# A change to a kernel

A Trainium2 kernel in raw Bass. Each change is traced through the code before it is run; then its result is given, and at the end why.

## The inputs

From the reference program:

~~~python
kernel_name = 'mk_adj_ffn_d1_adj_r2_20ecc3'
~~~

The reference program's inputs, by name, type and shape:

~~~text
x: float32 [128, 128, 128]
adj: float32 [128, 128, 128]
L0_gnn_e_weight: float32 [128, 128]
L0_gnn_Wx: float32 [128, 128]
L0_gnn_Wh: float32 [128, 128]
L0_gnn_b: float32 [128]
L0_ffn_gate_w: float32 [128, 16]
L0_ffn_gate_b: float32 [16]
L0_ffn_w1: float32 [16, 128, 256]
L0_ffn_b1: float32 [16, 256]
L0_ffn_w2: float32 [16, 256, 128]
L0_ffn_b2: float32 [16, 128]
L0_ffn_gamma: float32 [128]
L0_ffn_beta: float32 [128]
~~~

## The kernel

This version passes the check below. Parts that the changes do not touch are left out, as marked.

~~~python
from contextlib import ExitStack
import concourse.bass as bass
from concourse import mybir
F32 = mybir.dt.float32
BF16 = mybir.dt.bfloat16
I32 = mybir.dt.int32
U32 = mybir.dt.uint32
ALU = mybir.AluOpType
ACT = mybir.ActivationFunctionType
AX_X = mybir.AxisListType.X
P = 128
GROUPS = 2
NB = P // GROUPS
QUAD = 4
NQ = NB // QUAD
SPQ = 8
# ... lines 17 to 27 stand in the diff
        ps_agg = bank[0:2]
# ... lines 29 to 69 stand in the diff
        s_const = sem("s_const")
        s_prep = sem("s_prep")
        s_prepe = sem("s_prepe")
        s_bn = sem("s_bn")
        s_st = sem("s_st")
        s_pc = sem("s_pc")
        s_xs = sem("s_xs")
        s_m1 = sem("s_m1")
        s_ae = sem("s_ae")
        s_rn = sem("s_rn")
        s_th = sem("s_th")
        s_ht = sem("s_ht")
        s_x1 = sem("s_x1")
        s_b2 = sem("s_b2")
        s_v2 = sem("s_v2")
        s_pr = sem("s_pr")
        s_r2 = sem("s_r2")
        s_keep = sem("s_keep")
        s_xt = sem("s_xt")
        s_xe = sem("s_xe")
        s_lg = sem("s_lg")
        s_l1 = sem("s_l1")
        s_l2 = sem("s_l2")
# ... lines 93 to 105 stand in the diff
            body(first)
            if last - first > 1:
                with eng.Fori(first + 1, last) as J:
                    body(J)
        @block.sync
        def _(sp):
            for dst, src in ((eW_sb[:, :], eW), (Wx_sb[:, :], Wx), (Wh_sb[:, :], Wh),
                             (gw_sb[:, :], gate_w), (bcol[:, :], b.rearrange("(u o) -> u o", o=1)),
                             (gb_bc[:, :], gate_b.rearrange("(o e) -> o e", o=1).broadcast_to([P, NE]))):
                sp.dma_start(dst, src).then_inc(s_w, 16)
            def quad(J, u, Q):
                if not (isinstance(Q, int) and Q < UN):
                    sp.wait_ge(s_m1, Q - UN + 1)
                xv = xq[:, u, :].rearrange("p (b d) -> p b d", b=QUAD)
                av = aq[:, u, :].rearrange("p (b d) -> p b d", b=QUAD)
                sp.dma_start(xv, x_bt[:, bass.ds(QUAD * Q, QUAD), :]).then_inc(s_ld[u], 16)
                sp.dma_start(av, a_bt[:, bass.ds(QUAD * Q, QUAD), :]).then_inc(s_ld[u], 16)
            def tiles(u, TQ, g, q):
                if not (isinstance(TQ, int) and TQ < UN):
                    sp.wait_ge(s_x1, TQ - UN + 1)
                for tp in range(2):
                    dst = x2r[tp * NB:(tp + 1) * NB, u, :].rearrange("p (i d) -> p i d", i=QUAD)
                    sp.dma_start(dst, x_tb[tp, g, :, bass.ds(QUAD * q, QUAD), :]).then_inc(s_x2[u], 16)
            def b1(J):
# ... lines 130 to 143 stand in the diff
            g = nc.gpsimd
            g.memset(ident[:, :], 0.0).then_inc(s_pc, 1)
            g.memset(mhalf[:, :], -0.5)
            g.memset(eps_ln[:, :], LN_EPS)
            pool.wait_ge(s_pc, 1)
            g.affine_select(out=ident[:, :], in_=ident[:, :], compare_op=ALU.not_equal, fill=1.0, base=0,
# ... lines 150 to 157 stand in the diff
                g.tensor_scalar(sc[:, 0, :], nrm[:, h, :], GNN_EPS, None, ALU.max).then_inc(s_pc, 1)
                pool.wait_ge(s_pc, c + 1)
                g.tensor_tensor(sc[:, 2, :], sc[:, 0, :], sc[:, 1, :], ALU.mult).then_inc(s_pc, 1)
                pool.wait_ge(s_pc, c + 2)
                g.tensor_tensor(sc[:, 3, :], sc[:, 0, :], sc[:, 2, :], ALU.mult).then_inc(s_pc, 1)
                pool.wait_ge(s_pc, c + 3)
                g.tensor_tensor(sc[:, 4, :], sc[:, 3, :], mhalf[:, :], ALU.pow).then_inc(s_pc, 1)
                pool.wait_ge(s_pc, c + 4)
                if not (isinstance(Q, int) and Q < 2):
                    pool.wait_ge(s_m1, Q - 1)
                g.tensor_tensor(xs[:, h, :].rearrange("p (b d) -> p b d", b=QUAD),
                                xq[:, u, :].rearrange("p (b d) -> p b d", b=QUAD),
                                sc[:, 4, :].rearrange("p (b o) -> p b o", o=1).broadcast_to([P, QUAD, P]),
# ... lines 171 to 177 stand in the diff
                g.tensor_tensor(ve2[:, h, :], mvs[:, h, :, 1], eps_ln[:, :], ALU.add).then_inc(s_pr, 1)
                pool.wait_ge(s_pr, TQ + 1)
                g.tensor_tensor(rs2[:, bass.ds(QUAD * TQ, QUAD)], ve2[:, h, :], mhalf[:, :],
                                ALU.pow).then_inc(s_r2, 1)
                pool.wait_ge(s_ix, TQ + 1)
                g.tensor_copy(top_v[:, bass.ds(QUAD * TQ, QUAD), :], mx8[:, h, :, 0:2])
                g.tensor_copy(top_i[:, bass.ds(QUAD * TQ, QUAD), :], ix8[:, h, :, 0:2]).then_inc(s_kt, 1)
            def b1(J):
                for u in range(UN):
                    scale(u, UN * J + u)
            loop(pool, 0, NQ // UN, b1)
            def b2(J):
                for u in range(UN):
                    if not (isinstance(J, int) and J == 0 and u == 0):
                        keep((u + 1) % 2, UN * J + u - 1)
                    scale(u, NQ + UN * J + u)
# ... lines 194 to 200 left out
        def _(pe):
            mm = nc.tensor.matmul
            pe.wait_ge(s_w, 16 * 6)
            pe.wait_ge(s_const, 1)
            mm(bank[7][:, 0:P], eW_sb[:, :], center[:, :], start=True, stop=True).then_inc(s_prep, 1)
            pe.wait_ge(s_prepe, 1)
            mm(bank[7][:, P:2 * P], eWcT[:, :], Wx_sb[:, :], start=True, stop=True)
            mm(bank[7][:, 2 * P:2 * P + NE], center[:, :], gw_sb[:, :], start=True, stop=True).then_inc(s_prep, 1)
            pe.wait_ge(s_prepe, 2)
            def agg(u, Q, j):
                if j == 0:
                    pe.wait_ge(s_xs, Q + 1)
                    if not (isinstance(Q, int) and Q < 2):
                        pe.wait_ge(s_ae, Q - 1)
# ... lines 215 to 240 left out
            def steps(RQ, fresh, h_tile, TQ, agg_u, aggQ):
# ... lines 242 to 244 left out
                i = mm(bankr[:, :], Ec[:, :], AX[:, bass.ds(SPQ * RQ, SPQ), :], start=True, stop=True,
                       skip_group_check=True)
                if fresh:
                    i.then_inc(s_rn, 1)
                for k in range(SPQ):
                    S = SPQ * RQ + k
                    if not (fresh and k == 0):
                        pe.wait_ge(s_th, S)
                        prev = HT[:, (u_of[0] + (0 if k else 1)) % 2, ((k - 1) % SPQ) * NB:((k - 1) % SPQ + 1) * NB]
                        mm(bankr[:, k * NB:(k + 1) * NB], Wh_sb[:, :], prev, start=False, stop=True,
                           skip_group_check=True).then_inc(s_rn, 1)
# ... lines 256 to 265 left out
            def b1(J):
# ... lines 267 to 270 left out
            pe.wait_ge(s_ae, NQ)
            def b2(J):
# ... lines 273 to 280 left out
            pe.wait_ge(s_ae, 2 * NQ)
# ... lines 282 to 291 left out
        def _(act):
            a = nc.scalar.activation
            act.wait_ge(s_prep, 1)
            nc.scalar.copy(eWcT[:, :], bank[7][:, 0:P]).then_inc(s_prepe, 1)
            act.wait_ge(s_prep, 2)
            nc.scalar.copy(Ec[:, :], bank[7][:, P:2 * P])
            nc.scalar.copy(gwc[:, :], bank[7][:, 2 * P:2 * P + NE]).then_inc(s_prepe, 1)
            def agg_out(u, Q, g, q):
                act.wait_ge(s_m1, Q + 1)
                nc.scalar.copy(AX[:, g * P:(g + 1) * P, bass.ds(QUAD * q, QUAD)],
                               ps_agg[u % 2][:, :].rearrange("p (b t) -> p t b", b=QUAD)).then_inc(s_ae, 1)
            def x1T_out(h, TQ):
# ... lines 304 to 306 left out
                nc.scalar.copy(x1T[:, h, :], ps_xt[:, :]).then_inc(s_xe, 1)
            def steps(u, RQ, TQ, aggu, aggQ, aggq):
                for k in range(SPQ):
# ... lines 310 to 313 left out
                    a(HT[:, u % 2, k * NB:(k + 1) * NB], ps_rnn[u % 2][:, k * NB:(k + 1) * NB], ACT.Tanh,
                      bias=bcol[:, :]).then_inc(s_th, 1)
# ... lines 316 to 319 left out
            def b1(J):
# ... lines 321 to 323 left out
            def b2(J):
# ... lines 325 to 336 left out
        def _(dve):
            v = nc.vector
            def stats(u, Q):
                n = Q + 1
                h = u % 2
                dve.wait_ge(s_ld[u], (Q - u) * 8 + 32)
                if not (isinstance(Q, int) and Q < 2):
                    dve.wait_ge(s_xs, Q - 1)
# ... lines 345 to 352 left out
            def tile_a(u, h, TQ):
# ... lines 354 to 358 left out
                v.tensor_tensor(x1s[:, h, :], ps_ht[:, :], x2r[:, u, :], ALU.add).then_inc(s_x1, 1)
# ... lines 360 to 370 left out
            def tile_c(u, h, TQ):
                dve.wait_ge(s_lg, TQ + 1)
                dve.wait_ge(s_r2, TQ + 1)
                v.tensor_tensor(lgs[:, h, :, :], ps_lg[:, 0:QUAD * NE].rearrange("p (i e) -> p i e", i=QUAD),
                                rs2[:, bass.ds(QUAD * TQ, QUAD)].rearrange("p (i o) -> p i o", o=1)
                                .broadcast_to([P, QUAD, NE]), ALU.mult).then_inc(s_l1, 1)
                dve.wait_ge(s_l1, TQ + 1)
                v.tensor_tensor(lgs[:, h, :, :], lgs[:, h, :, :],
                                gb_bc[:, :].rearrange("p (o e) -> p o e", o=1).broadcast_to([P, QUAD, NE]),
                                ALU.add).then_inc(s_l2, 1)
# ... lines 381 to 390 left out
            def b1(J):
# ... lines 392 to 395 left out
            def b2(J):
                for u in range(UN):
# ... lines 398 to 402 left out
                    stats(u, NQ + UN * J + u)
                    if not start:
                        tile_c(*t)
            loop(dve, 0, NQ // UN, b2)
            def b3(J):
                for u in range(UN):
                    t = (u - 1) % UN, (u + 1) % 2, NQ + UN * J + u - 1
                    tile_a(*t)
                    tile_b(*t)
                    tile_c(*t)
            loop(dve, 0, NQ // UN, b3)
            t = UN - 1, 1, 2 * NQ - 1
            tile_a(*t)
# ... lines 416 to 574 stand in the diff
    import numpy as _np
    import concourse.bacc as _bacc
    from concourse import mybir as _mybir
    from concourse.bass_utils import run_bass_kernel_spmd as _run
    nc = _bacc.Bacc("TRN2", target_bir_lowering=False, num_devices=1)
    arrays, args = {}, []
    for name in _INS:
        a = _np.ascontiguousarray(inputs[name])
        arrays[f"in_{name}_dram"] = a
        args.append(nc.dram_tensor(f"in_{name}_dram", a.shape, _mybir.dt.from_np(a.dtype), kind="ExternalInput").ap())
    args.append(nc.dram_tensor("out_0_dram", inputs['x'].shape, F32, kind="ExternalOutput").ap())
    build(nc, *args)
    r = _run(nc, [arrays], core_ids=[0])
    return r.results[0]["out_0_dram"]
~~~

## The check

Each version is built for the chip and then run in the instruction-level simulator with its race detector on. The run must end, and the outputs must be finite and agree with the reference within bounds. A version can fail by a data race, a semaphore race, a deadlock, NaN or inf, wrong values, a read of memory that it has not written, or a refusal by the build. The simulator fills memory that was never written with NaN and refuses most reads of bytes that still belong to an earlier tile. The race detector takes semaphore waits and drains, with what follows from them, as order. Queue order serves between TensorE's matmuls and transposes, except in the row-tile case below; on another engine it does not order a compute instruction's write after an earlier compute instruction's read, whatever the distance. It also counts as data races, when nothing orders them, two engines on one PSUM bank and 32-partition quadrant, reads included; two matmuls from different row tiles of one tiling mode into one bank and quadrant; and two Pool instructions in which different Q7 cores both read or both write the same 16 partitions, the cores being counted from each operand's start partition. A wait on an engine's compute instruction covers its earlier compute instructions. Most reads of SBUF or PSUM bytes last written under another tensor's name are refused, padding included.

## Change 1, to the kernel above

~~~diff
--- before.py
+++ after.py
@@ -17,11 +17,21 @@
 UN = 4
 GNN_EPS = 1e-7
 LN_EPS = 1e-5
+C_RSTD, C_NMR, C_W1, C_W2, C_POS2, C_TOKEN = range(P, P + 6)
+W_A = P + 6
+W_B = W_A + P
+NOWHERE = 1 << 16
 def build(nc, x, adj, eW, Wx, Wh, b, gate_w, gate_b, w1, b1, w2, b2, gamma, beta, out):
     NE, _, F = w1.shape
+    NBLK = P + NE
+    NQUAD = NBLK // QUAD
+    NIT = NBLK + 8
     with ExitStack() as ctx:
         def sb(name, shape, dt=F32):
             return ctx.enter_context(nc.sbuf_tensor(name, shape, dt))
+        front = ExitStack()
+        def fsb(name, shape, dt=F32):
+            return front.enter_context(nc.sbuf_tensor(name, shape, dt))
         def sem(name):
             return ctx.enter_context(nc.semaphore(name))
         bank = [ctx.enter_context(nc.psum_tensor(f"bank{i}", [P, 512], F32)) for i in range(8)]
@@ -29,41 +39,42 @@
         ps_rnn = bank[2:4]
         ps_ht, ps_xt, ps_lg = bank[4], bank[5], bank[6]
         ident = sb("ident", [P, P])
-        center = sb("center", [P, P])
-        eW_sb = sb("eW_sb", [P, P])
-        Wx_sb = sb("Wx_sb", [P, P])
-        Wh_sb = sb("Wh_sb", [P, P])
-        bcol = sb("bcol", [P, 1])
-        gw_sb = sb("gw_sb", [P, NE])
-        gb_bc = sb("gb_bc", [P, NE])
-        eWcT = sb("eWcT", [P, P])
-        Ec = sb("Ec", [P, P])
-        gwc = sb("gwc", [P, NE])
         mhalf = sb("mhalf", [P, QUAD])
         eps_ln = sb("eps_ln", [P, QUAD])
-        xq = sb("xq", [P, UN, QUAD * P])
-        aq = sb("aq", [P, UN, QUAD * P])
-        xs = sb("xs", [P, 2, QUAD * P])
-        AX = sb("AX", [P, GROUPS * P, NB])
-        HT = sb("HT", [P, 2, QUAD * P])
-        x2r = sb("x2r", [P, UN, QUAD * P])
-        x1s = sb("x1s", [P, 2, QUAD * P])
-        x1T = sb("x1T", [P, 2, QUAD * P])
-        R0 = sb("R0", [P, P, P])
-        bnb = sb("bnb", [P, 2, QUAD, 6])
-        mv = sb("mv", [P, 2, QUAD, 2])
-        nrm = sb("nrm", [P, 2, QUAD])
-        sc = sb("sc", [P, 5, QUAD])
-        bnb2 = sb("bnb2", [P, 2, QUAD, 6])
+        rows = sb("rows", [P, P, W_A])
         mv2 = sb("mv2", [P, P, 2])
         rs2 = sb("rs2", [P, P])
-        ve2 = sb("ve2", [P, 2, QUAD])
-        lgs = sb("lgs", [P, 2, QUAD, NE])
-        mvs = sb("mvs", [P, 2, QUAD, 2])
-        mx8 = sb("mx8", [P, 2, QUAD, 8])
-        ix8 = sb("ix8", [P, 2, QUAD, 8], U32)
         top_v = sb("top_v", [P, P, 2])
         top_i = sb("top_i", [P, P, 2])
+        filler = sb("filler", [P, W_B])
+        center = fsb("center", [P, P])
+        eW_sb = fsb("eW_sb", [P, P])
+        Wx_sb = fsb("Wx_sb", [P, P])
+        Wh_sb = fsb("Wh_sb", [P, P])
+        bcol = fsb("bcol", [P, 1])
+        gw_sb = fsb("gw_sb", [P, NE])
+        gb_bc = fsb("gb_bc", [P, NE])
+        eWcT = fsb("eWcT", [P, P])
+        Ec = fsb("Ec", [P, P])
+        gwc = fsb("gwc", [P, NE])
+        xq = fsb("xq", [P, UN, QUAD * P])
+        aq = fsb("aq", [P, UN, QUAD * P])
+        xs = fsb("xs", [P, 2, QUAD * P])
+        AX = fsb("AX", [P, GROUPS * P, NB])
+        HT = fsb("HT", [P, 2, QUAD * P])
+        x2r = fsb("x2r", [P, UN, QUAD * P])
+        x1s = fsb("x1s", [P, 2, QUAD * P])
+        x1T = fsb("x1T", [P, 2, QUAD * P])
+        bnb = fsb("bnb", [P, 2, QUAD, 6])
+        mv = fsb("mv", [P, 2, QUAD, 2])
+        nrm = fsb("nrm", [P, 2, QUAD])
+        sc = fsb("sc", [P, 5, QUAD])
+        bnb2 = fsb("bnb2", [P, 2, QUAD, 6])
+        ve2 = fsb("ve2", [P, 2, QUAD])
+        lgs = fsb("lgs", [P, 2, QUAD, NE])
+        mvs = fsb("mvs", [P, 2, QUAD, 2])
+        mx8 = fsb("mx8", [P, 2, QUAD, 8])
+        ix8 = fsb("ix8", [P, 2, QUAD, 8], U32)
         s_ld = [sem(f"s_ld{i}") for i in range(UN)]
         s_x2 = [sem(f"s_x2{i}") for i in range(UN)]
         s_w = sem("s_w")
@@ -93,13 +104,17 @@
         s_mx = sem("s_mx")
         s_ix = sem("s_ix")
         s_kt = sem("s_kt")
+        s_fill = sem("s_fill")
+        s_fv = sem("s_fv")
+        dram_a = nc.dram_tensor("rows_by_first", [NBLK * P, W_A], F32)
+        dram_b = nc.dram_tensor("rows_by_second", [NBLK * P, W_B], F32)
         x_bt = x.rearrange("b l d -> l b d")
         a_bt = adj.rearrange("b l m -> l b m")
         x_tb = x.rearrange("(g b) (i two) d -> two g b i d", g=GROUPS, two=2)
         o_tb = out.rearrange("(g b) (i two) d -> two g b i d", g=GROUPS, two=2)
-        front = ExitStack()
         block = front.enter_context(nc.Block())
         def hold(eng, semaphore, value):
+            value = value if isinstance(value, int) else eng.to_reg(value)
             eng.wait_ge(s_const, 1)
             eng.wait_ge(semaphore, value)
         def loop(eng, first, last, body):
@@ -130,14 +145,24 @@
                 for u in range(UN):
                     quad(J, u, UN * J + u)
             loop(sp, 0, NQ // UN, b1)
+            def fill(J):
+                n = NBLK // 8
+                for dram, w in ((dram_a, W_A), (dram_b, W_B)):
+                    sp.dma_start(dram.ap().rearrange("(i p) w -> p i w", p=P)[:, bass.ds(n * J, n), :],
+                                 filler[:, 0:w].rearrange("p (o w) -> p o w", o=1).broadcast_to([P, n, w])
+                                 ).then_inc(s_fill, 16)
             def b2(J):
                 for u in range(UN):
                     quad(J, u, NQ + UN * J + u)
                     tiles(u, UN * J + u, 0, UN * J + u)
+                if isinstance(J, int):
+                    sp.wait_ge(s_fv, 1)
+                fill(J)
             loop(sp, 0, NQ // UN, b2)
             def b3(J):
                 for u in range(UN):
                     tiles(u, NQ + UN * J + u, 1, UN * J + u)
+                fill(J + 4)
             loop(sp, 0, NQ // UN, b3)
         @block.gpsimd
         def _(pool):
@@ -150,8 +175,12 @@
                             pattern=[[-1, P]], channel_multiplier=1).then_inc(s_pc, 1)
             pool.wait_ge(s_pc, 2)
             g.tensor_scalar(center[:, :], ident[:, :], -1.0 / P, None, ALU.add).then_inc(s_const, 1)
+            g.memset(filler[:, :], 0.0).then_inc(s_pc, 1)
+            pool.wait_ge(s_pc, 3)
+            g.iota(filler[:, C_POS2:C_TOKEN + 1].bitcast(I32), [[0, 2]], base=NOWHERE,
+                   channel_multiplier=1).then_inc(s_fv, 1)
             def scale(u, Q):
-                c = 2 + 4 * Q
+                c = 3 + 4 * Q
                 pool.wait_ge(s_st, Q + 1)
                 h = u % 2
                 g.tensor_tensor(sc[:, 1, :], mv[:, h, :, 1], eps_ln[:, :], ALU.add)
@@ -171,7 +200,7 @@
                                 ALU.mult).then_inc(s_xs, 1)
             def keep(h, TQ):
                 pool.wait_ge(s_x1, TQ + 1)
-                g.tensor_copy(R0[:, bass.ds(QUAD * TQ, QUAD), :],
+                g.tensor_copy(rows[:, bass.ds(QUAD * TQ, QUAD), 0:P],
                               x1s[:, h, :].rearrange("p (i d) -> p i d", i=QUAD)).then_inc(s_keep, 1)
                 pool.wait_ge(s_v2, TQ + 1)
                 g.tensor_copy(mv2[:, bass.ds(QUAD * TQ, QUAD), :], mvs[:, h, :, :])
@@ -416,159 +445,430 @@
             tile_b(*t)
             tile_c(*t)
         front.close()
-        W1 = AX[:, 80:144, :].rearrange("p a b -> p (a b)").rearrange("p (e f) -> p e f", e=NE)
-        W2 = AX[:, 144:208, :].rearrange("p a b -> p (a b)").rearrange("p (e c f) -> p e c f", e=NE, c=2)
-        b1c = sb("b1c", [P, NE, 2])
-        b2r = sb("b2r", [1, NE * P])
-        ones = sb("ones", [1, P])
+        W1b = sb("W1b", [P, NE, F + 2])
+        W2 = sb("W2", [P, NE, 2, P])
+        b2k = sb("b2k", [P, P])
+        b2hi = sb("b2hi", [P, P], BF16)
+        b2mid = sb("b2mid", [P, P], BF16)
+        b2lo = sb("b2lo", [P, P], BF16)
+        b2s = sb("b2s", [P, P], BF16)
+        sel = sb("sel", [P, NE, P], BF16)
         gm_bc = sb("gm_bc", [P, P])
         bt_bc = sb("bt_bc", [P, P])
-        Gt = AX[:, 0:32, :].rearrange("p a b -> p (a b)").rearrange("p (t e) -> p t e", e=NE)
-        Gu = AX[:, 32:64, :].rearrange("p a b -> p (a b)").rearrange("p (t e) -> p t e", e=NE)
-        ixf = AX[:, 64:80, :].rearrange("p a b -> p (a b)").rearrange("p (t e) -> p t e", e=8)
+        ones = sb("ones", [P, P], BF16)
+        neg_tri = sb("neg_tri", [P, P], BF16)
+        iota_e = sb("iota_e", [P, NE])
+        iota_i = sb("iota_i", [P, NIT])
+        tok = sb("tok", [P, P], I32)
+        tokf = sb("tokf", [P, P], I32)
         e2 = sb("e2", [P, P])
         w_1 = sb("w_1", [P, P])
-        w_2 = sb("w_2", [P, P])
-        zs = sb("zs", [P, 512])
-        zT = sb("zT", [P, 512])
-        acc = sb("acc", [P, 512])
-        hs = sb("hs", [P, 2, 512])
-        nmr = sb("nmr", [P, P])
+        M = sb("M", [P, NE, P], BF16)
+        zeros = sb("zeros", [P, 512])
+        cum = sb("cum", [P, NE, P])
+        cend = sb("cend", [P, NE])
+        cnt = sb("cnt", [P, NE])
+        cnti = sb("cnti", [P, NE], I32)
+        nbi = sb("nbi", [P, NE], I32)
+        nb = sb("nb", [P, NE])
+        iend = sb("iend", [P, NE])
+        off = sb("off", [P, NE])
+        posf = sb("posf", [P, P])
+        pos1 = sb("pos1", [P, P], I32)
+        cmp = sb("cmp", [1, NIT, NE - 1])
+        etf = sb("etf", [1, NIT])
+        et_act = sb("et_act", [1, 2, NIT], I32)
+        et_pe = sb("et_pe", [1, 2, NIT], I32)
+        R = sb("R", [P, UN, QUAD, W_B])
+        zq = sb("zq", [P, 2, QUAD * P])
+        xT = sb("xT", [P, 2, QUAD * P])
+        wr = sb("wr", [P, 2, QUAD, F + 2])
+        hs = sb("hs", [P, QUAD, 2 * P])
         fst = sb("fst", [P, QUAD, 6])
         fmv = sb("fmv", [P, QUAD, 2])
+        fve = sb("fve", [P, QUAD])
+        fsd = sb("fsd", [P, QUAD])
         frs = sb("frs", [P, QUAD])
-        iota_e = sb("iota_e", [P, NE])
-        d = {k: sem("d_" + k) for k in ("w", "c", "v", "e", "z", "zt", "ze", "h", "hr", "o", "acc", "b", "r", "out", "p")}
+        r_w, r_c, r_v, r_e, r_M, r_ps, r_b, r_pool = (sem("r_" + k) for k in ("w", "c", "v", "e", "M", "ps", "b", "pool"))
+        ready = sem("ready")
+        scat_a = sem("scat_a")
+        e_ld = [sem(f"e_ld{i}") for i in range(UN)]
+        e_sc = [sem(f"e_sc{i}") for i in range(UN)]
+        e_z, e_zt, e_xe, e_wc, e_h, e_r0, e_r1, e_o, e_acc, e_bn, e_ag, e_ve, e_sd, e_f1, e_f2, e_fin, e_rs = (
+            sem("e_" + k) for k in ("z", "zt", "xe", "wc", "h", "r0", "r1", "o", "acc", "bn", "ag", "ve", "sd", "f1",
+                                    "f2", "fin", "rs"))
+        out_rows = out.rearrange("b l d -> (b l) d")
+        qa = dram_a.ap().rearrange("(q j p) w -> p q j w", p=P, j=QUAD)
+        qb = dram_b.ap().rearrange("(q j p) w -> p q j w", p=P, j=QUAD)
+        ps_z, ps_h, ps_o = bank[0:2], bank[2:6], bank[6:8]
+        scrap = sb("scrap", [P, 1])
+        limit = {}
+        def scatter(dst, idx, src, n):
+            return nc.gpsimd.indirect_dma_start(dst, bass.IndirectOffsetOnAxis(ap=idx, axis=0), src, None,
+                                                bounds_check=limit[n], oob_is_err=False)
         with nc.Block() as block:
+            def passes(eng, body):
+                for r in range(2):
+                    n = NQUAD // UN
+                    for u in range(UN):
+                        body(r, u, u + NQUAD * r, u, False)
+                    with eng.Fori(1, n - 1) as J:
+                        for u in range(UN):
+                            body(r, UN * J + u, UN * J + u + NQUAD * r, u, False)
+                    for u in range(UN):
+                        q = NQUAD - UN + u
+                        body(r, q, q + NQUAD * r, u, u == UN - 1)
             @block.sync
             def _(sp):
-                sp.dma_start(W1, w1.rearrange("e h f -> h e f")).then_inc(d["w"], 16)
-                sp.dma_start(W2, w2.rearrange("e (c f) h -> f e c h", c=2)).then_inc(d["w"], 16)
+                for k in range(3):
+                    sp.dma_start(b2k[k * NE:(k + 1) * NE, :], b2).then_inc(r_w, 16)
                 for c in range(2):
-                    sp.dma_start(b1c[:, :, c], b1.rearrange("e (c f) -> c f e", c=2)[c], allow_slow_non_contiguous=True).then_inc(d["w"], 16)
-                sp.dma_start(b2r[:, :], b2.rearrange("(o e) h -> o (e h)", o=1)).then_inc(d["w"], 16)
-                sp.dma_start(gm_bc[:, :], gamma.rearrange("(o e) -> o e", o=1).broadcast_to([P, P])).then_inc(d["w"], 16)
-                sp.dma_start(bt_bc[:, :], beta.rearrange("(o e) -> o e", o=1).broadcast_to([P, P])).then_inc(d["w"], 16)
-                for g in range(2):
-                    with sp.Fori(0, NQ) as q:
-                        TQ = q + NQ * g
-                        sp.wait_ge(d["b"], 4 * TQ + 4)
-                        for tp in range(2):
-                            sp.dma_start(o_tb[tp, g, :, bass.ds(QUAD * q, QUAD), :],
-                                         acc[tp * NB:(tp + 1) * NB, :].rearrange("p (i d) -> p i d", i=QUAD)).then_inc(d["out"], 16)
-                sp.wait_ge(d["out"], 32 * 32)
+                    sp.dma_start(W1b[:, :, F + c], b1.rearrange("e (c f) -> c f e", c=2)[c],
+                                 allow_slow_non_contiguous=True).then_inc(r_w, 16)
+                sp.dma_start(W1b[:, :, 0:F], w1.rearrange("e h f -> h e f")).then_inc(r_w, 16)
+                sp.dma_start(W2[:, :, :, :], w2.rearrange("e (c f) h -> f e c h", c=2)).then_inc(r_w, 16)
+                for dst, src in ((gm_bc, gamma), (bt_bc, beta)):
+                    sp.dma_start(dst[:, :], src.rearrange("(o e) -> o e", o=1).broadcast_to([P, P])).then_inc(r_w, 16)
+                def quad(r, q, G, u, last):
+                    if isinstance(q, int) and q == 0:
+                        sp.wait_ge(scat_a, 16 * P)
+                    if not (isinstance(G, int) and G < UN):
+                        sp.wait_ge(e_sc[u], 16 * (G - u))
+                    if r == 0:
+                        sp.dma_start(R[:, u, :, 0:W_A], qa[:, bass.ds(q, 1), :, :].rearrange("p o j w -> p (o j) w")
+                                     ).then_inc(e_ld[u], 16)
+                    else:
+                        sp.dma_start(R[:, u, :, :], qb[:, bass.ds(q, 1), :, :].rearrange("p o j w -> p (o j) w")
+                                     ).then_inc(e_ld[u], 16)
+                for r in range(2):
+                    if r == 0:
+                        for u in range(UN):
+                            quad(r, u, u, u, False)
+                    else:
+                        for u in range(UN):
+                            sp.wait_ge(e_sc[u], 16 * NQUAD)
+                    with sp.Fori(1 - r, NQUAD // UN) as J:
+                        for u in range(UN):
+                            quad(r, UN * J + u, UN * J + u + NQUAD * r, u, False)
+                for u in range(UN):
+                    sp.wait_ge(e_sc[u], 16 * 2 * NQUAD)
             @block.gpsimd
             def _(pool):
-                nc.gpsimd.memset(ones[:, :], 1.0)
-                nc.gpsimd.iota(iota_e[:, :], [[1, NE]], base=0, channel_multiplier=0, allow_small_or_imprecise_dtypes=True).then_inc(d["c"], 1)
-                with pool.Fori(0, 32) as TQ:
-                    pool.wait_ge(d["r"], TQ + 1)
-                    nc.gpsimd.tensor_tensor(frs[:, :], frs[:, :], mhalf[:, :], ALU.pow).then_inc(d["p"], 1)
+                g = nc.gpsimd
+                g.memset(ones[:, :], 1.0).then_inc(r_pool, 1)
+                g.memset(neg_tri[:, :], -1.0).then_inc(r_pool, 1)
+                g.memset(zeros[:, :], 0.0)
+                pool.wait_ge(r_pool, 2)
+                g.affine_select(out=neg_tri[:, :], in_=neg_tri[:, :], compare_op=ALU.is_ge, fill=0.0, base=0,
+                                pattern=[[-1, P]], channel_multiplier=1)
+                g.iota(iota_e[:, :], [[1, NE]], base=0, channel_multiplier=0, allow_small_or_imprecise_dtypes=True)
+                g.iota(iota_i[:, :], [[1, NIT]], base=-1, channel_multiplier=0,
+                       allow_small_or_imprecise_dtypes=True).then_inc(r_pool, 1)
+                pool.wait_ge(r_pool, 3)
+                for tp in range(2):
+                    g.iota(tok[tp * NB:(tp + 1) * NB, :].rearrange("p (g i) -> p g i", g=GROUPS),
+                           [[NB * P, GROUPS], [2, NB]], base=tp, channel_multiplier=P).then_inc(r_pool, 1)
+                    pool.wait_ge(r_pool, 4 + tp)
+                g.memset(sel[:, :, :], 0.0).then_inc(r_c, 1)
+                pool.wait_ge(r_c, 1)
+                g.tensor_copy(rows[:, :, C_TOKEN].bitcast(I32), tok[:, :]).then_inc(r_pool, 1)
+                for k in range(3):
+                    g.affine_select(out=sel[:, :, :], in_=sel[:, :, :], compare_op=ALU.not_equal, fill=1.0,
+                                    base=-NE * k, pattern=[[-1, NE], [0, P]],
+                                    channel_multiplier=1).then_inc(r_pool, 1)
+                    pool.wait_ge(r_pool, 7 + k)
+                for n in (NBLK * P, P * P):
+                    limit[n] = pool.to_reg(n - 1)
+                pool.wait_ge(ready, 1)
+                pool.wait_ge(s_fill, 16 * 16)
+                for t in range(P):
+                    scatter(dram_a.ap(), pos1[:, t:t + 1], rows[:, t, :], NBLK * P).then_inc(scat_a, 16)
+                def quad(r, q, G, u, last):
+                    for j in range(QUAD):
+                        if r == 0:
+                            hold(pool, e_acc, QUAD * G + j + 1)
+                            scatter(dram_b.ap(), R[:, u, j, C_POS2:C_POS2 + 1].bitcast(I32), R[:, u, j, :],
+                                    NBLK * P).then_inc(e_sc[u], 16)
+                        else:
+                            if j == 0:
+                                hold(pool, e_fin, G - NQUAD + 1)
+                            scatter(out_rows, R[:, u, j, C_TOKEN:C_TOKEN + 1].bitcast(I32), R[:, u, j, W_A:W_B],
+                                    P * P).then_inc(e_sc[u], 16)
+                passes(pool, quad)
             @block.tensor
             def _(pe):
                 mm = nc.tensor.matmul
-                pe.wait_ge(d["w"], 16 * 7)
-                pe.wait_ge(d["c"], 1)
-                with pe.Fori(0, 32) as TQ:
-                    pe.wait_ge(d["z"], TQ + 1)
-                    for j in range(QUAD):
-                        i = nc.tensor.transpose(ps_ht[:, j * P:(j + 1) * P], zs[:, j * P:(j + 1) * P], ident[:, :])
-                    i.then_inc(d["zt"], 1)
-                    pe.wait_ge(d["ze"], TQ + 1)
-                    for e in range(NE):
-                        for c in range(2):
-                            mm(ps_rnn[c][:, :], W1[:, e, c * P:(c + 1) * P], zT[:, :], start=True, stop=True).then_inc(d["h"], 1)
-                        pe.wait_ge(d["hr"], 2 * NE * TQ + 2 * e + 2)
-                        for j in range(QUAD):
-                            o = ps_agg[0][:, j * P:(j + 1) * P]
-                            mm(o, hs[:, 0, j * P:(j + 1) * P], W2[:, e, 0, :], start=True, stop=False)
-                            mm(o, hs[:, 1, j * P:(j + 1) * P], W2[:, e, 1, :], start=False, stop=False)
-                            i = mm(o, ones[:, :], b2r[:, e * P:(e + 1) * P], start=False, stop=True)
-                        i.then_inc(d["o"], 1)
-                        pe.wait_ge(d["acc"], NE * TQ + e + 1)
+                pe.wait_ge(r_c, 1)
+                for r in range(2):
+                    pe.wait_ge(r_M, r + 1)
+                    if r == 1:
+                        pe.wait_ge(r_b, 1)
+                    for c in range(4):
+                        mm(bank[c][:, :], ones[:, :], M[:, 4 * c:4 * c + 4, :].rearrange("p e t -> p (e t)"),
+                           start=True, stop=True)
+                        mm(bank[4 + c][:, :], neg_tri[:, :], M[:, 4 * c:4 * c + 4, :].rearrange("p e t -> p (e t)"),
+                           start=True, stop=True).then_inc(r_ps, 1)
+                pe.wait_ge(ready, 1)
+                pe.wait_ge(r_w, 16 * 9)
+                pe.wait_ge(r_v, 1)
+                def turn(G, u):
+                    pe.wait_ge(e_z, G + 1)
+                    if not (isinstance(G, int) and G < 2):
+                        pe.wait_ge(e_xe, G - 1)
+                    for j in range(QUAD):
+                        i = nc.tensor.transpose(ps_z[u % 2][:, j * P:(j + 1) * P], zq[:, u % 2, j * P:(j + 1) * P],
+                                                ident[:, :])
+                    i.then_inc(e_zt, 1)
+                def first(G, u, j):
+                    it = QUAD * G + j
+                    if j == 0:
+                        pe.wait_ge(e_xe, G + 1)
+                    pe.wait_ge(e_wc, it + 1)
+                    if not (isinstance(G, int) and G < 1):
+                        pe.wait_ge(e_r0, it - 3)
+                        pe.wait_ge(e_r1, it - 3)
+                    for c in range(2):
+                        i = mm(ps_h[j][:, c * P:(c + 1) * P], wr[:, u % 2, j, c * P:(c + 1) * P],
+                               xT[:, u % 2, j * P:(j + 1) * P], start=True, stop=True)
+                    i.then_inc(e_h, 1)
+                def second(G, u, j, e):
+                    it = QUAD * G + j
+                    if j == 0 and not (isinstance(G, int) and G < 2):
+                        pe.wait_ge(e_acc, it - 4)
+                    pe.wait_ge(e_r0, it + 1)
+                    pe.wait_ge(e_r1, it + 1)
+                    o = ps_o[u % 2][:, j * P:(j + 1) * P]
+                    mm(o, sel[:, bass.ds(e, 1), :].rearrange("p o m -> p (o m)"), b2s[:, :], start=True, stop=False,
+                       skip_group_check=True)
+                    for c in range(2):
+                        i = mm(o, hs[:, j, c * P:(c + 1) * P],
+                               W2[:, bass.ds(e, 1), c, :].rearrange("p o f -> p (o f)"), start=False, stop=c == 1,
+                               skip_group_check=True)
+                    i.then_inc(e_o, 1)
+                def quad(r, q, G, u, last):
+                    e = [pe.value_load(et_pe[0:1, r, bass.ds(QUAD * q + j, 1)], min_val=0, max_val=NE - 1)
+                         for j in range(QUAD)]
+                    start = isinstance(q, int) and q == 0
+                    if start:
+                        turn(G, u)
+                    for j in range(QUAD):
+                        first(G, u, j)
+                        if j == 2 and not last:
+                            turn(G + 1, (u + 1) % UN)
+                        if j:
+                            second(G, u, j - 1, e[j])
+                        elif not start:
+                            second(G - 1, (u - 1) % UN, QUAD - 1, e[0])
+                    if last:
+                        second(G, u, QUAD - 1, pe.value_load(et_pe[0:1, r, QUAD * q + QUAD:QUAD * q + QUAD + 1],
+                                                            min_val=0, max_val=NE - 1))
+                passes(pe, quad)
             @block.scalar
             def _(act):
-                act.wait_ge(d["w"], 16 * 7)
-                act.wait_ge(d["v"], 1)
-                nc.scalar.activation(e2[:, :], e2[:, :], ACT.Exp).then_inc(d["e"], 1)
-                with act.Fori(0, 32) as TQ:
-                    act.wait_ge(d["zt"], TQ + 1)
-                    nc.scalar.copy(zT[:, :], ps_ht[:, :]).then_inc(d["ze"], 1)
-                    for e in range(NE):
-                        for c in range(2):
-                            act.wait_ge(d["h"], 2 * NE * TQ + 2 * e + c + 1)
-                            nc.scalar.activation(hs[:, c, :], ps_rnn[c][:, :], ACT.Relu, bias=b1c[:, e, c:c + 1]).then_inc(d["hr"], 1)
+                a = nc.scalar.activation
+                act.wait_ge(r_v, 1)
+                a(e2[:, :], e2[:, :], ACT.Exp).then_inc(r_e, 1)
+                act.wait_ge(ready, 1)
+                act.wait_ge(r_w, 16 * 9)
+                def turn_out(G, u):
+                    act.wait_ge(e_zt, G + 1)
+                    nc.scalar.copy(xT[:, u % 2, :], ps_z[u % 2][:, :]).then_inc(e_xe, 1)
+                def weights(G, u, j, e):
+                    if not (isinstance(G, int) and G < 2):
+                        act.wait_ge(e_h, QUAD * (G - 2) + j + 1)
+                        act.wait_ge(e_r0, QUAD * (G - 2) + j + 1)
+                    nc.scalar.copy(wr[:, u % 2, j, :], W1b[:, bass.ds(e, 1), :].rearrange("p o f -> p (o f)")
+                                   ).then_inc(e_wc, 1)
+                def relu(G, u, j):
+                    it = QUAD * G + j
+                    act.wait_ge(e_h, it + 1)
+                    if not (isinstance(G, int) and G < 1):
+                        act.wait_ge(e_o, it - 3)
+                    a(hs[:, j, P:2 * P], ps_h[j][:, P:2 * P], ACT.Relu, bias=wr[:, u % 2, j, F + 1:F + 2]
+                      ).then_inc(e_r1, 1)
+                def root(G):
+                    n = G - NQUAD
+                    act.wait_ge(e_ve, n + 1)
+                    if not (isinstance(n, int) and n < 1):
+                        act.wait_ge(e_rs, n)
+                    a(fsd[:, :], fve[:, :], ACT.Sqrt).then_inc(e_sd, 1)
+                def experts(r, q):
+                    return [act.value_load(et_act[0:1, r, bass.ds(QUAD * q + j, 1)], min_val=0, max_val=NE - 1)
+                            for j in range(QUAD)]
+                def quad(r, q, G, u, last):
+                    start = isinstance(q, int) and q == 0
+                    if start:
+                        for j, e in enumerate(experts(r, q)):
+                            weights(G, u, j, e)
+                        turn_out(G, u)
+                    e = None if last else experts(r, q + 1)
+                    for j in range(QUAD):
+                        relu(G, u, j)
+                        if not last:
+                            weights(G + 1, (u + 1) % UN, j, e[j])
+                        if j == 2 and not last:
+                            turn_out(G + 1, (u + 1) % UN)
+                        if j == 1 and r == 1 and not start:
+                            root(G - 1)
+                    if last and r == 1:
+                        root(G)
+                passes(act, quad)
             @block.vector
             def _(dve):
                 v = nc.vector
+                chain = sem("r_chain")
                 n = [0]
-                s_c = sem("d_chain")
-                s_f = sem("d_final")
                 def link(i):
                     n[0] += 1
-                    i.then_inc(s_c, 1)
-                    dve.wait_ge(s_c, n[0])
-                dve.wait_ge(d["w"], 16 * 7)
-                dve.wait_ge(d["c"], 1)
-                v.tensor_tensor(e2[:, :], top_v[:, :, 1], top_v[:, :, 0], ALU.subtract).then_inc(d["v"], 1)
-                dve.wait_ge(d["e"], 1)
+                    i.then_inc(chain, 1)
+                    dve.wait_ge(chain, n[0])
+                def bct(t, k=NE):
+                    return t.rearrange("p (o t) -> p o t", o=1).broadcast_to([P, k, P])
+                def bce(t):
+                    return t.rearrange("p (e o) -> p e o", o=1).broadcast_to([P, NE, P])
+                v.tensor_tensor(e2[:, :], top_v[:, :, 1], top_v[:, :, 0], ALU.subtract).then_inc(r_v, 1)
+                dve.wait_ge(r_w, 16 * 3)
+                dve.wait_ge(r_c, 1)
+                B = 3 * NE
+                link(v.memset(b2s[:, :], 0.0))
+                link(v.tensor_copy(b2hi[0:B, :], b2k[0:B, :]))
+                link(v.tensor_tensor(b2k[0:B, :], b2k[0:B, :], b2hi[0:B, :], ALU.subtract))
+                link(v.tensor_copy(b2mid[0:B, :], b2k[0:B, :]))
+                link(v.tensor_tensor(b2k[0:B, :], b2k[0:B, :], b2mid[0:B, :], ALU.subtract))
+                link(v.tensor_copy(b2lo[0:B, :], b2k[0:B, :]))
+                link(v.tensor_copy(b2s[0:B, :], b2lo[0:B, :]))
+                link(v.tensor_copy(b2s[0:2 * NE, :], b2mid[0:2 * NE, :]))
+                link(v.tensor_copy(b2s[0:NE, :], b2hi[0:NE, :]))
+                for r in range(2):
+                    link(v.tensor_tensor(M[:, :, :], bce(iota_e[:, :]), bct(top_i[:, :, r]), ALU.is_equal))
+                    v.memset(posf[:, 0:1], 0.0).then_inc(r_M, 1)
+                    for c in range(4):
+                        dve.wait_ge(r_ps, 4 * r + c + 1)
+                        link(v.tensor_tensor_scan(cum[:, 4 * c:4 * c + 4, :].rearrange("p e t -> p (e t)"),
+                                                  bank[c][:, :], zeros[:, :],
+                                                  0.0 if c == 0 else cum[:, 4 * c - 1, P - 1:P], ALU.add, ALU.add))
+                    link(v.tensor_copy(cend[:, :], cum[:, :, P - 1]))
+                    link(v.tensor_copy(cnt[:, 0:1], cend[:, 0:1]))
+                    link(v.tensor_tensor(cnt[:, 1:NE], cend[:, 1:NE], cend[:, 0:NE - 1], ALU.subtract))
+                    link(v.tensor_scalar(cnti[:, :], cnt[:, :], float(P - 1), None, ALU.add))
+                    link(v.tensor_scalar(nbi[:, :], cnti[:, :], 7, None, ALU.arith_shift_right))
+                    link(v.tensor_copy(nb[:, :], nbi[:, :]))
+                    link(v.tensor_tensor_scan(iend[:, :], nb[:, :], zeros[:, 0:NE], 0.0, ALU.add, ALU.add))
+                    link(v.tensor_tensor(off[:, :], iend[:, :], nb[:, :], ALU.subtract))
+                    link(v.tensor_scalar(off[:, :], off[:, :], float(P), None, ALU.mult))
+                    link(v.tensor_tensor(off[:, :], off[:, :], cend[:, :], ALU.subtract))
+                    link(v.tensor_tensor(off[:, :], off[:, :], cnt[:, :], ALU.add))
+                    for e in range(NE):
+                        i = v.scalar_tensor_tensor(out=cum[:, e, :], in0=cum[:, e, :], scalar=off[:, e:e + 1],
+                                                   in1=bank[4 + e // 4][:, (e % 4) * P:(e % 4 + 1) * P],
+                                                   op0=ALU.add, op1=ALU.add)
+                    n[0] += 1
+                    i.then_inc(chain, 1)
+                    if r == 0:
+                        v.memset(posf[:, 0:1], 0.0).then_inc(r_b, 1)
+                    dve.wait_ge(chain, n[0])
+                    link(v.tensor_tensor(cum[:, :, :], cum[:, :, :], M[:, :, :], ALU.mult))
+                    link(v.tensor_reduce(posf[:, :], cum[:, :, :].rearrange("p e t -> p t e"), AX_X, ALU.add))
+                    dst = pos1[:, :] if r == 0 else rows[:, :, C_POS2].bitcast(I32)
+                    link(v.tensor_copy(dst, posf[:, :]))
+                    link(v.tensor_tensor(cmp[:, :, :],
+                                         iota_i[0:1, :].rearrange("p (i o) -> p i o", o=1)
+                                         .broadcast_to([1, NIT, NE - 1]),
+                                         iend[0:1, 0:NE - 1].rearrange("p (o e) -> p o e", o=1)
+                                         .broadcast_to([1, NIT, NE - 1]), ALU.is_ge))
+                    link(v.tensor_reduce(etf[:, :], cmp[:, :, :], AX_X, ALU.add))
+                    link(v.tensor_copy(et_pe[:, r, :], etf[:, :]))
+                    link(v.tensor_copy(et_act[:, r, 0:NIT - 1], etf[:, 1:NIT]))
+                dve.wait_ge(r_e, 1)
                 link(v.tensor_scalar(w_1[:, :], e2[:, :], 1.0, None, ALU.add))
                 link(v.reciprocal(w_1[:, :], w_1[:, :]))
-                link(v.tensor_tensor(w_2[:, :], w_1[:, :], e2[:, :], ALU.mult))
-                def bc(t):
-                    return t.rearrange("p (t o) -> p t o", o=1).broadcast_to([P, P, NE])
-                io = iota_e[:, :].rearrange("p (o e) -> p o e", o=1).broadcast_to([P, P, NE])
-                link(v.tensor_tensor(Gt, io, top_i[:, :, 0:1].broadcast_to([P, P, NE]), ALU.is_equal))
-                link(v.tensor_tensor(Gt, Gt, bc(w_1[:, :]), ALU.mult))
-                link(v.tensor_tensor(Gu, io, top_i[:, :, 1:2].broadcast_to([P, P, NE]), ALU.is_equal))
-                link(v.tensor_tensor(Gu, Gu, bc(w_2[:, :]), ALU.mult))
-                link(v.tensor_tensor(Gt, Gt, Gu, ALU.add))
-                link(v.tensor_tensor(nmr[:, :], mv2[:, :, 0], rs2[:, :], ALU.mult))
-                link(v.tensor_scalar(nmr[:, :], nmr[:, :], -1.0, None, ALU.mult))
-                with dve.Fori(0, 32) as TQ:
-                    if True:
-                        for j in range(QUAD):
-                            T = QUAD * TQ + j
-                            i = v.tensor_scalar(zs[:, j * P:(j + 1) * P], R0[:, T, :], rs2[:, bass.ds(T, 1)], nmr[:, bass.ds(T, 1)], ALU.mult, ALU.add)
-                        i.then_inc(d["z"], 1)
-                        dve.wait_ge(d["z"], TQ + 1)
-                        dve.wait_ge(d["out"], 32 * TQ)
-                        v.tensor_copy(acc[:, :], zs[:, :]).then_inc(d["b"], 1)
-                        dve.wait_ge(d["b"], 4 * TQ + 1)
-                        for e in range(NE):
-                            dve.wait_ge(d["o"], NE * TQ + e + 1)
-                            if e:
-                                dve.wait_ge(d["acc"], NE * TQ + e)
-                            for j in range(QUAD):
-                                T = QUAD * TQ + j
-                                a = acc[:, j * P:(j + 1) * P]
-                                i = v.scalar_tensor_tensor(out=a, in0=ps_agg[0][:, j * P:(j + 1) * P], scalar=Gt[:, T, e:e + 1],
-                                                           in1=a, op0=ALU.mult, op1=ALU.add)
-                            i.then_inc(d["acc"], 1)
-                        dve.wait_ge(d["acc"], NE * TQ + NE)
-                        for j in range(QUAD):
-                            i = v.bn_stats(fst[:, j, :], acc[:, j * P:(j + 1) * P])
-                        i.then_inc(d["b"], 1)
-                        hold(dve, d["b"], 4 * TQ + 2)
-                        for j in range(QUAD):
-                            i = v.bn_aggr(fmv[:, j, :], fst[:, j, :])
-                        i.then_inc(d["b"], 1)
-                        dve.wait_ge(d["b"], 4 * TQ + 3)
-                        v.tensor_scalar(frs[:, :], fmv[:, :, 1], LN_EPS, None, ALU.add).then_inc(d["r"], 1)
-                        dve.wait_ge(d["p"], TQ + 1)
-                        for j in range(QUAD):
-                            a = acc[:, j * P:(j + 1) * P]
-                            i = v.tensor_scalar(a, a, fmv[:, j, 0:1], frs[:, j:j + 1], ALU.subtract, ALU.mult)
-                        i.then_inc(s_f, 1)
-                        dve.wait_ge(s_f, 3 * TQ + 1)
-                        a4 = acc[:, :].rearrange("p (j d) -> p j d", j=QUAD)
-                        def bd(t):
-                            return t[:, :].rearrange("p (o d) -> p o d", o=1).broadcast_to([P, QUAD, P])
-                        v.tensor_tensor(a4, a4, bd(gm_bc), ALU.mult).then_inc(s_f, 1)
-                        dve.wait_ge(s_f, 3 * TQ + 2)
-                        v.tensor_tensor(a4, a4, bd(bt_bc), ALU.add).then_inc(s_f, 1)
-                        dve.wait_ge(s_f, 3 * TQ + 3)
-                        v.tensor_tensor(a4, a4, R0[:, bass.ds(QUAD * TQ, QUAD), :], ALU.add).then_inc(d["b"], 1)
+                link(v.tensor_tensor(rows[:, :, C_W2], w_1[:, :], e2[:, :], ALU.mult))
+                v.tensor_copy(rows[:, :, C_W1], w_1[:, :])
+                v.tensor_copy(rows[:, :, C_RSTD], rs2[:, :])
+                link(v.tensor_tensor(w_1[:, :], mv2[:, :, 0], rs2[:, :], ALU.mult))
+                link(v.tensor_scalar(rows[:, :, C_NMR], w_1[:, :], -1.0, None, ALU.mult))
+                dve.wait_ge(r_pool, 9)
+                dve.wait_ge(r_w, 16 * 9)
+                v.memset(posf[:, 0:1], 0.0).then_inc(ready, 1)
+                def zed(r, G, u):
+                    dve.wait_ge(e_ld[u], 4 * (G - u) + 16)
+                    if not (isinstance(G, int) and G < 2):
+                        dve.wait_ge(e_zt, G - 1)
+                    for j in range(QUAD):
+                        i = v.tensor_scalar(zq[:, u % 2, j * P:(j + 1) * P], R[:, u, j, 0:P],
+                                            R[:, u, j, C_RSTD:C_RSTD + 1], R[:, u, j, C_NMR:C_NMR + 1],
+                                            ALU.mult, ALU.add)
+                    i.then_inc(e_z, 1)
+                def relu(G, u, j):
+                    it = QUAD * G + j
+                    dve.wait_ge(e_h, it + 1)
+                    if not (isinstance(G, int) and G < 1):
+                        dve.wait_ge(e_o, it - 3)
+                    v.tensor_scalar(hs[:, j, 0:P], ps_h[j][:, 0:P], wr[:, u % 2, j, F:F + 1], 0.0, ALU.add,
+                                    ALU.max).then_inc(e_r0, 1)
+                def share(r, G, u, j):
+                    it = QUAD * G + j
+                    dve.wait_ge(e_o, it + 1)
+                    w = C_W2 if r else C_W1
+                    y = R[:, u, j, W_A:W_B]
+                    v.scalar_tensor_tensor(out=y, in0=ps_o[u % 2][:, j * P:(j + 1) * P], scalar=R[:, u, j, w:w + 1],
+                                           in1=y if r else zq[:, u % 2, j * P:(j + 1) * P], op0=ALU.mult,
+                                           op1=ALU.add).then_inc(e_acc, 1)
+                def norm_a(G, u):
+                    m = G - NQUAD
+                    hold(dve, e_acc, QUAD * G + QUAD)
+                    for j in range(QUAD):
+                        i = v.bn_stats(fst[:, j, :], R[:, u, j, W_A:W_B])
+                    i.then_inc(e_bn, 1)
+                    hold(dve, e_bn, m + 1)
+                    v.memset(scrap[:, :], 0.0)
+                    for j in range(QUAD):
+                        i = v.bn_aggr(fmv[:, j, :], fst[:, j, :])
+                    i.then_inc(e_ag, 1)
+                    dve.wait_ge(e_ag, m + 1)
+                    v.tensor_scalar(fve[:, :], fmv[:, :, 1], LN_EPS, None, ALU.add).then_inc(e_ve, 1)
+                def norm_b(G, u):
+                    m = G - NQUAD
+                    for j in range(QUAD):
+                        y = R[:, u, j, W_A:W_B]
+                        i = v.scalar_tensor_tensor(out=y, in0=y, scalar=fmv[:, j, 0:1], in1=gm_bc[:, :],
+                                                   op0=ALU.subtract, op1=ALU.mult)
+                    i.then_inc(e_f1, 1)
+                    dve.wait_ge(e_sd, m + 1)
+                    v.reciprocal(frs[:, :], fsd[:, :]).then_inc(e_rs, 1)
+                    dve.wait_ge(e_rs, m + 1)
+                    dve.wait_ge(e_f1, m + 1)
+                    for j in range(QUAD):
+                        y = R[:, u, j, W_A:W_B]
+                        i = v.scalar_tensor_tensor(out=y, in0=y, scalar=frs[:, j:j + 1], in1=R[:, u, j, 0:P],
+                                                   op0=ALU.mult, op1=ALU.add)
+                    i.then_inc(e_f2, 1)
+                    dve.wait_ge(e_f2, m + 1)
+                    y = R[:, u, :, W_A:W_B]
+                    v.tensor_tensor(y, y, bt_bc[:, :].rearrange("p (o d) -> p o d", o=1).broadcast_to([P, QUAD, P]),
+                                    ALU.add).then_inc(e_fin, 1)
+                def quad(r, q, G, u, last):
+                    start = isinstance(q, int) and q == 0
+                    if start:
+                        zed(r, G, u)
+                    for j in range(QUAD):
+                        relu(G, u, j)
+                        if j:
+                            share(r, G, u, j - 1)
+                        elif not start:
+                            share(r, G - 1, (u - 1) % UN, QUAD - 1)
+                            if r:
+                                norm_a(G - 1, (u - 1) % UN)
+                        if j == 0 and not last:
+                            zed(r, G + 1, (u + 1) % UN)
+                        if j == 2 and r and not start:
+                            norm_b(G - 1, (u - 1) % UN)
+                    if last:
+                        share(r, G, u, QUAD - 1)
+                        if r:
+                            norm_a(G, u)
+                            norm_b(G, u)
+                passes(dve, quad)
 _INS = ['x', 'adj', 'L0_gnn_e_weight', 'L0_gnn_Wx', 'L0_gnn_Wh', 'L0_gnn_b', 'L0_ffn_gate_w', 'L0_ffn_gate_b',
         'L0_ffn_w1', 'L0_ffn_b1', 'L0_ffn_w2', 'L0_ffn_b2', 'L0_ffn_gamma', 'L0_ffn_beta']
 def kernel(**inputs):
~~~

### Trace

1. The diff, in order.
- Constants and pools: six record columns 128 to 133, `W_A` = 134, `W_B` = 262, `NOWHERE` = 65536. With NE = 16, `NBLK` = 144, `NQUAD` = 36 and `NIT` = 152. Front buffers move to the `front` stack; `R0` becomes `rows`.
- Semaphores `s_fill` and `s_fv`, DRAM `dram_a` and `dram_b`, and `hold` turning a value into a register.
- SP: `fill` writes both DRAM tables from `filler`. Pool: builds `filler`, moves the `s_pc` base from 2 to 3, and makes `keep` write `rows`.
- Back end: rewritten as routing (banks 0 to 7, `M`, `cum`, `pos1`), 128 scatters, and two passes over 36 quads using `R`, `zq`, `xT`, `wr`, `hs`, `ps_z` (banks 0, 1), `ps_h` (banks 2 to 5) and `ps_o` (banks 6, 7).

2. Is there space? Persistent: `rows` 128·134·4 = 68608 B, the rest about 6 KB. Front: `AX` 65536, `xq`, `aq`, `x2r` 8192 each, four buffers of 4096, the rest under 6 KB, so about 112 KB. Back, with F = 256: `W1b` 16512, `W2` 16384, `R` 16768, `cmp` 9120, `wr` 8256, `cum` 8192, the rest some 30 KB, so about 105 KB. The larger total is near 187 KB, below the Trainium skill's usable 208 KiB. It closes.

3. Do the fill counts agree? `loop(sp, 0, NQ // UN, b2)` runs J = 0 to 3 and `b3` calls `fill(J + 4)`, so block indices 0 to 7 cover 8·18 = 144 blocks. Two DMAs each make 16, and `pool.wait_ge(s_fill, 16 * 16)` takes exactly that. The first fill waits on `s_fv`, whose iota follows the memset through `s_pc` 3. The extra `s_pc` increment is matched by `c = 3 + 4 * Q`. It closes.

4. Does `R` slot reuse hold? A slot gets four scatters of 16 per visit. For G = 4, u = 0, SP waits for `16 * (G - u)` = 64; for G = 8, 128. The middle wait `16 * NQUAD` = 576 is nine visits of 64, so pass 1 reads `dram_b` only after all its writes. `e_ld[u]` is awaited at `4 * (G - u) + 16`: 16, 32, and at G = 71, u = 3, 288 = 18·16. Columns `W_A:W_B` are first written by `share` in pass 0 before the scatter reads them, which `hold(pool, e_acc, QUAD * G + j + 1)` orders. It closes.

5. Are expert indices aligned? `iota_i` has base -1, so `et_pe[i]` describes block i-1. `second(G, u, j - 1, e[j])` and the last read at 4·35+4 = 144 fit. `et_act` is shifted by one, so it describes block i. Padding rows carry index 65536+p, above both bounds, so they are dropped. It closes.

6. Routing on DVE: does every write follow earlier reads? `link` waits after each chained instruction, but these lines are not all linked:
`link(v.tensor_tensor(rows[:, :, C_W2], w_1[:, :], e2[:, :], ALU.mult))`
`v.tensor_copy(rows[:, :, C_W1], w_1[:, :])`
`v.tensor_copy(rows[:, :, C_RSTD], rs2[:, :])`
`link(v.tensor_tensor(w_1[:, :], mv2[:, :, 0], rs2[:, :], ALU.mult))`.
The second reads `w_1`, the fourth overwrites it, and no wait lies between. The last wait covers only the `C_W2` product. The check says that queue order outside TensorE does not order a write after an earlier read. This is a data race on `w_1` by that rule.

7. PSUM in the routing part: does PE's second round overwrite banks being read? `pe.wait_ge(r_b, 1)` follows a DVE memset issued after the last bank read of round 0, so round 1 is ordered. Within a round, DVE scans bank c after `r_ps` = 4r+c+1, while PE writes later banks only. It closes.

8. The hidden layer on G = 0, j = 0. PE writes both hidden halves into bank 2: `ps_h[j][:, c * P:(c + 1) * P]` for c = 0 and 1, then raises `e_h` to 1. DVE does `dve.wait_ge(e_h, it + 1)` and reads `ps_h[j][:, 0:P]`. ACT does `act.wait_ge(e_h, it + 1)` and reads `ps_h[j][:, P:2 * P]`. Both are released by the same increment. Is there any wait of one on the other?
ACT's `relu` otherwise waits `e_o` at `it - 3`, only for G ≥ 1, and DVE's waits the same. ACT's `weights` waits `e_r0` for G ≥ 2, at `QUAD * (G - 2) + j + 1`, which is an older DVE relu. So `e_r0` and `e_r1` of item `it` are joined only on PE, first at `second`, after both reads. The columns are disjoint, but the bank is one and all four quadrants are shared. The Trainium skill's PSUM page says a ScalarE read with a VectorE read on one bank and quadrant raises `PSUM_COLLISION`, disjoint columns included, and that guarding must go by bank and quadrant. The check counts it as a race, reads included. The same pair recurs in banks 3, 4 and 5 and at every later G: at G = 20, j = 2 both wait `e_h` 83 and read bank 4.

9. The output banks: `second(G, u, j, e)` writes 128 columns of `ps_o[u % 2]`, and `share` reads block j after `e_o` = it+1. PE waits for `e_acc` only when `j == 0` and G ≥ 2. At G = 0, `share(0, 0)` reads bank 6 columns 0 to 127 after `e_o` 1. PE's `second(0, 1)` writes bank 6 columns 128 to 255 after waiting `e_r0` 2 and `e_r1` 2. In DVE's order relu(0,1) comes before share(0,0), so `e_r0` = 2 does not cover the share. A TensorE write and a VectorE read on one bank and quadrant are thus unordered as well.

10. Reuse of `zq` in pass 0: `share(0, 0, 0, 3)` reads `zq[:, 0, 384:512]`, and `zed(0, 2, 2)` follows, waiting only `e_ld[2]` ≥ 16 and `e_zt` ≥ 1. Neither depends on that share, so the write after read on DVE rests on queue order again.

11. Could a deadlock come earlier? At the first quad `zed(0)` feeds `turn(0)`, `turn_out(0)`, then `first(0..)` after `weights(0)`. For G = 1, j = 0, `first` waits `e_r0` ≥ 1, already raised in quad 0. `second(G - 1, 3)` waits `e_r0` and `e_r1` of item 4G-1, issued before the next quad. No cycle appears, and no operand seen is on a forbidden memory: Pool touches no PSUM.

12. The finding: in program order the `w_1` write after read of step 6 is met first, then the pair of unordered reads of one bank by DVE and ACT in step 8, present at the first item whatever the schedule. Steps 9 and 10 add more of the same kind. All are memory races rather than wrong sums, hangs or refusals. The forecast is a data race.

Verdict before the run: it fails with a data race (chance of passing: 4 in 100).

### Result

The version failed with a semaphore race.

~~~text
SemaphoreRace: DVE (I-10714) waits for semaphore $137 r_w >= 48, which can be met by SP (I-3545) (incremented it to 16), SP (I-3546) (incremented it to 32), SP (I-3547) (incremented it to 48) and also by SP (I-3549) (incremented it to 80), SP (I-3550) (incremented it to 96), SP (I-3551) (incremented it to 112): on hardware the wait may pass after either.
~~~

## Trying a fix

DVE's `dve.wait_ge(r_w, 16 * 3)` is the wait for at least 48. SP raises `r_w` by 16 for each of nine DMAs: three loads of `b2k`, two bias slices and `W1b`, `W2`, `gm_bc`, `bt_bc`. I-3545 to I-3547 give 16, 32, 48; I-3549 to I-3551 are later loads that give 80, 96, 112. SP waits between none of them, and nothing orders their completions, so increments of later loads can fill the 48 while a `b2k` copy is still in flight. The added DVE line with a partial count set this off. With these loads unordered on one semaphore, the wait has to count every increment that may be in flight: 9 * 16 = 144. PE, ACT and DVE's later wait already use that total, so raising this one line suffices without a further semaphore.

~~~diff
--- before.py
+++ after.py
@@ -728,5 +728,5 @@
                     return t.rearrange("p (e o) -> p e o", o=1).broadcast_to([P, NE, P])
                 v.tensor_tensor(e2[:, :], top_v[:, :, 1], top_v[:, :, 0], ALU.subtract).then_inc(r_v, 1)
-                dve.wait_ge(r_w, 16 * 3)
+                dve.wait_ge(r_w, 16 * 9)
                 dve.wait_ge(r_c, 1)
                 B = 3 * NE
~~~

All nine DMAs are issued without a wait in front, so 144 is always reached and no increment remains that could stand in for another. Neither space nor any other count changes. The semaphore race should be gone, but it may have hidden the memory races of steps 6, 8, 9 and 10: `w_1`, the shared `ps_h` and `ps_o` banks, and `zq`. Recounted, none of those has an ordering wait, so another failure is the likelier outcome. Chance of passing: 12 in 100.

The patched version failed with a data race.

~~~text
RaceCondition: Single-core race (core 0)
WRITE(w_1) without proper synchronization with prior op READ(w_1) which is DVE instruction #991, but this WRITE is only synchronized with DVE instructions through #990.
Prior Instruction I-10877 : DVE TensorCopy wait:S[r_chain]>=60 out=[dt.float32@rows_set+130:[[17152, 128], [134, 128]]] in=[dt.float32@w_1_set:[[128, 128], [1, 128]]] 
Current Instruction I-10879 : DVE TensorTensor out=[dt.float32@w_1_set:[[128, 128], [1, 128]]] in=[dt.float32@mv2_set:[[256, 128], [2, 128]], dt.float32@rs2_set:[[128, 128], [1, 128]]] op=AluOpType.mult  update:S[r_chain]++1
~~~

### A second try, on top of the first

The first try's cause held: the `r_w` race is gone, and a race that it hid shows. I-10877 copies `w_1` into `C_W1` and raises no semaphore; I-10879 then writes `mv2 * rs2` into `w_1`. The wait for 60 covers only the `C_W2` product, so sync reaches DVE #990 and not the copy, #991. Step 6 names it. The copy must be linked. The added code omits such order elsewhere: `zed` overwrites `zq` after `share` read it, cured by a wait on `e_acc`; DVE and ACT read one `ps_h` bank after one `e_h`, cured by a bank per half, reused after two items; PE writes an `ps_o` bank while `share` reads it, cured by alternating the banks by `j` and waiting for the share two items back.

~~~diff
--- before.py
+++ after.py
@@ -629,14 +629,14 @@
                         pe.wait_ge(e_r1, it - 3)
                     for c in range(2):
-                        i = mm(ps_h[j][:, c * P:(c + 1) * P], wr[:, u % 2, j, c * P:(c + 1) * P],
+                        i = mm(ps_h[2 * (j % 2) + c][:, 0:P], wr[:, u % 2, j, c * P:(c + 1) * P],
                                xT[:, u % 2, j * P:(j + 1) * P], start=True, stop=True)
                     i.then_inc(e_h, 1)
                 def second(G, u, j, e):
                     it = QUAD * G + j
-                    if j == 0 and not (isinstance(G, int) and G < 2):
-                        pe.wait_ge(e_acc, it - 4)
+                    if not (isinstance(G, int) and G < 1 and j < 2):
+                        pe.wait_ge(e_acc, it - 1)
                     pe.wait_ge(e_r0, it + 1)
                     pe.wait_ge(e_r1, it + 1)
-                    o = ps_o[u % 2][:, j * P:(j + 1) * P]
+                    o = ps_o[j % 2][:, j * P:(j + 1) * P]
                     mm(o, sel[:, bass.ds(e, 1), :].rearrange("p o m -> p (o m)"), b2s[:, :], start=True, stop=False,
                        skip_group_check=True)
@@ -685,5 +685,5 @@
                     if not (isinstance(G, int) and G < 1):
                         act.wait_ge(e_o, it - 3)
-                    a(hs[:, j, P:2 * P], ps_h[j][:, P:2 * P], ACT.Relu, bias=wr[:, u % 2, j, F + 1:F + 2]
+                    a(hs[:, j, P:2 * P], ps_h[2 * (j % 2) + 1][:, 0:P], ACT.Relu, bias=wr[:, u % 2, j, F + 1:F + 2]
                       ).then_inc(e_r1, 1)
                 def root(G):
@@ -784,5 +784,5 @@
                 link(v.reciprocal(w_1[:, :], w_1[:, :]))
                 link(v.tensor_tensor(rows[:, :, C_W2], w_1[:, :], e2[:, :], ALU.mult))
-                v.tensor_copy(rows[:, :, C_W1], w_1[:, :])
+                link(v.tensor_copy(rows[:, :, C_W1], w_1[:, :]))
                 v.tensor_copy(rows[:, :, C_RSTD], rs2[:, :])
                 link(v.tensor_tensor(w_1[:, :], mv2[:, :, 0], rs2[:, :], ALU.mult))
@@ -795,4 +795,5 @@
                     if not (isinstance(G, int) and G < 2):
                         dve.wait_ge(e_zt, G - 1)
+                        dve.wait_ge(e_acc, QUAD * G - QUAD)
                     for j in range(QUAD):
                         i = v.tensor_scalar(zq[:, u % 2, j * P:(j + 1) * P], R[:, u, j, 0:P],
@@ -805,5 +806,5 @@
                     if not (isinstance(G, int) and G < 1):
                         dve.wait_ge(e_o, it - 3)
-                    v.tensor_scalar(hs[:, j, 0:P], ps_h[j][:, 0:P], wr[:, u % 2, j, F:F + 1], 0.0, ALU.add,
+                    v.tensor_scalar(hs[:, j, 0:P], ps_h[2 * (j % 2)][:, 0:P], wr[:, u % 2, j, F:F + 1], 0.0, ALU.add,
                                     ALU.max).then_inc(e_r0, 1)
                 def share(r, G, u, j):
@@ -812,5 +813,5 @@
                     w = C_W2 if r else C_W1
                     y = R[:, u, j, W_A:W_B]
-                    v.scalar_tensor_tensor(out=y, in0=ps_o[u % 2][:, j * P:(j + 1) * P], scalar=R[:, u, j, w:w + 1],
+                    v.scalar_tensor_tensor(out=y, in0=ps_o[j % 2][:, j * P:(j + 1) * P], scalar=R[:, u, j, w:w + 1],
                                            in1=y if r else zq[:, u % 2, j * P:(j + 1) * P], op0=ALU.mult,
                                            op1=ALU.add).then_inc(e_acc, 1)
~~~

PE waits for both relus of item `it - 2` in `second` before `first` reuses that pair of banks, and `e_acc` at `it - 1` is reached by the share two items back, which needs no later matmul; no cycle appears. Before `zed`, `e_acc` at 4G - 4 is DVE's own finished share. No buffer is added. The risk left is a hidden fault in the scatters, the register loads or a left-out line. Chance of passing: 66 in 100.

The patched version passed the check.

The run confirms the patched version as a whole: the check reports no race. The `ps_h`, `ps_o` and `zq` hunks were not tested alone, and no run reported those races; it was not run on a chip. The patch cures the faults. It orders more than the fault asks for: from the first try, DVE's `b2s` work, and the routing behind it, waits for all nine loads, though `b2s` needs three. The new wait on `e_acc` in `second` adds no order. DVE issues the share of item `it - 2` before the relu of item `it`, so the wait on `e_r0` at `it + 1` already covers that share once the banks alternate by `j`.

## Why change 1 failed

The check names a semaphore race as a failure, and the Trainium skill's DMA page gives the ground: DMAs in flight that share a semaphore can satisfy a wait before the earlier data lands. A chip could therefore split a stale `b2k` into `b2s` (not run). Before the change, the back end waited `16 * 7` for its seven loads.

The second fault falls under the check's rule that DVE queue order does not order a write after an earlier read.

The trace in hindsight. No step visited `dve.wait_ge(r_w, 16 * 3)`. Step 1 passed over the weight loads, and steps 3 and 4 recounted `s_fill`, `s_pc`, `e_ld` and `e_sc`, but not `r_w`.

Step 12 is false where it ranks the `w_1` overwrite first: the `r_w` wait stands ahead of the whole routing part, and of step 6, in DVE's own order. Its forecast of a data race therefore named the wrong kind for this run.

Step 6 holds: the run after the first try reported that race. The faults of steps 8, 9 and 10 follow from the check's rules, but no run reported them. The patched version orders them too: `ps_h` gets one bank per half, `ps_o` alternates by `j` with a wait on `e_acc`, and `zed` waits for the earlier `share`.

To carry over. When a new block loads several tensors by DMA on one semaphore, add up all its increments in flight. A wait below that total identifies the landed loads only if each increment it does not count is ordered after the wait, or after the increments that it counts. Where neither order exists, as here, an early consumer needs such an order, the full count or a semaphore of its own.
